# A change to a kernel

A Trainium2 kernel in raw Bass. Each change is traced through the code before it is run; then its result is given, and at the end why.

## The inputs

The reference program's inputs, by name, type and shape:

~~~text
x: float32 [4, 512, 256]
ctx_1024: float32 [4, 1024, 256]
mask_1x1xSxS2_ik0: int32 [1, 1, 512, 1024]
L0_attn_w_qkv: float32 [256, 3072]
L0_attn_w_o: float32 [1024, 256]
L0_attn_log_p: float32 [16, 1, 1]
L0_attn_log_a: float32 [16, 1, 1]
L0_attn_w1: float32 [32, 32]
L0_attn_b1: float32 [32]
L0_attn_w2: float32 [32, 16]
L0_attn_b2: float32 [16]
L0_xattn_Wq: float32 [256, 256]
L0_xattn_Wk: float32 [256, 256]
L0_xattn_Wv: float32 [256, 256]
L0_xattn_Wo: float32 [256, 256]
L0_xattn_bo: float32 [256]
L0_ffn_Wq: float32 [256, 512]
L0_ffn_Wk: float32 [256, 512]
L0_ffn_Ws: float32 [256, 40]
L0_ffn_Wd: float32 [256, 40]
L0_ffn_Wv: float32 [5, 256, 64]
L0_ffn_Wo: float32 [5, 64, 256]
L1_attn_W_qkv: float32 [768, 256]
L1_attn_W_o: float32 [256, 256]
L1_xattn_w_q: float32 [256, 256]
L1_xattn_b_q: float32 [256]
L1_xattn_w_k: float32 [256, 256]
L1_xattn_b_k: float32 [256]
L1_xattn_w_v: float32 [256, 256]
L1_xattn_b_v: float32 [256]
L1_xattn_w_o: float32 [256, 256]
L1_xattn_b_o: float32 [256]
L1_ffn_gate_w: float32 [32, 256]
L1_ffn_gate_bias: float32 [32]
L1_ffn_w_gate: float32 [32, 128, 256]
L1_ffn_w_up: float32 [32, 128, 256]
L1_ffn_w_down: float32 [32, 256, 128]
L1_ffn_sh_gate: float32 [256, 256]
L1_ffn_sh_up: float32 [256, 256]
L1_ffn_sh_down: float32 [256, 256]
~~~

## The kernel

This version passes the check below. Parts that the changes do not touch are left out, as marked.

~~~python
import itertools
import numpy as np
import concourse.bass as bass
from concourse import mybir
from contextlib import ExitStack
F32 = mybir.dt.float32
BF16 = mybir.dt.bfloat16
I32 = mybir.dt.int32
U32 = mybir.dt.uint32
ALU = mybir.AluOpType
ACT = mybir.ActivationFunctionType
AX = mybir.AxisListType
P = 128
B, S, DM = 4, 512, 256
NI = S // P
KD = DM // P
CTX = 1024
BANK = 512
NEG = -1e30
MASKED = -float(2 ** 30)
STAGES = "ABCDEF"
# ... lines 22 to 39 left out
        self.eng, self.sem, self.n = eng, sem, 0
    def link(self, ins):
        self.n += 1
        ins.then_inc(self.sem, 1)
        self.eng.wait_ge(self.sem, self.n)
# ... lines 45 to 50 left out
class Steps:
    def __init__(self, eng, bars, clears):
        self.eng, self.bars, self.clears, self.k = eng, bars, clears, 0
    def end(self):
# ... lines 55 to 60 left out
    def end_round(self, sems=()):
        if self.clears:
            clear_all(self.eng, sems)
        self.end()
        while self.k % NBARS:
            self.end()
class Attn16:
# ... lines 68 to 78 left out
        self.step = 2 if rope else 1
# ... lines 80 to 94 left out
    def bank(self, e):
# ... lines 96 to 108 left out
        return sum(len(self.pairs_at(x)) for x in range(t))
    def slot_order(self):
        ns, lead = self.ns, 4
        rate = 2 * ns // self.half
        tiles = [("s", h, e) for h in range(NH) for e in range(ns)]
        order, ends, at = list(tiles[:2 * ns + lead]), [], 2 * ns + lead
# ... lines 115 to 130 left out
NH = 16
HD = 16
NE, NSH = 32, 2
# ... lines 134 to 143 stand in the diff
CFG = {"B": CB, "D": CD, "E": CE}
QPART = [0, 0, 0, 1, 1, 2]
# ... lines 146 to 148 left out
HEAD_GROUPS = [(0, 2), (2, 2), (4, 4)]
# ... lines 150 to 158 left out
def decoder(nc, io, out, rounds=B):
    ctx = ExitStack()
    with ctx:
        def sb(name, shape, dt=F32):
            return ctx.enter_context(nc.sbuf_tensor(name, shape, dt))
        def sem(name):
            s = ctx.enter_context(nc.semaphore(name))
            counting.append(s)
# ... lines 167 to 173 stand in the diff
        identb = sb("identb", [P, P], BF16)
        caus = sb("caus", [P, P], BF16)
# ... lines 176 to 183 left out
        mv = sb("mv", [P, NI, 2])
        rstd = sb("rstd", [P, NI])
# ... lines 186 to 190 left out
        boE = sb("boE", [P, DM])
        ones = sb("ones_row", [1, P])
# ... lines 193 to 205 stand in the diff
        gateB = sb("gateB", [P, NE])
        rank5 = sb("rank5", [P, 5])
# ... lines 208 to 215 left out
        WCOLS = 3712
        wbuf = sb("wbuf", [P, 2, WCOLS])
        ps = ctx.enter_context(nc.psum_tensor("ps", [P, 8, BANK], F32))
        bars = [ctx.enter_context(nc.semaphore(f"phase{k}")) for k in range(NBARS)]
        setup_loaded = ctx.enter_context(nc.semaphore("setup_loaded"))
        setup_dve = ctx.enter_context(nc.semaphore("setup_dve"))
        setup_pool_sem = ctx.enter_context(nc.semaphore("setup_pool"))
        setup_pe_sem = ctx.enter_context(nc.semaphore("setup_pe"))
        setup_act = ctx.enter_context(nc.semaphore("setup_act"))
        ctx_loaded = sem("ctx_loaded")
        x_stored = ctx.enter_context(nc.semaphore("x_stored"))
        scattered = ctx.enter_context(nc.semaphore("scattered"))
# ... lines 228 to 238 left out
        next_xn = sem("next_xn")
# ... lines 240 to 242 left out
        sm = {}
# ... lines 244 to 247 left out
                    sm[c, n] = sm["B", n] if c == "D" and "B" in STAGES else sem(f"{n}_{c}")
# ... lines 249 to 274 left out
        ORDER = [s for s in "BCDE" if s in STAGES]
        slot_of = {s: n % 2 for n, s in enumerate(ORDER)}
        def W(stage, first, cols):
            return wbuf[:, slot_of[stage], first:first + cols]
        def ln_stats(ch, rows, var, early=()):
# ... lines 280 to 285 left out
            nc.vector.tensor_scalar(mv[:, :, 1], mv[:, :, 1], 1e-5, None, ALU.add).then_inc(var, 1)
        def ln_scaled(dve, ch, rows, powered, n, done, to=xn):
            dve.wait_ge(powered, n + 1)
            ch.link(nc.vector.tensor_tensor(rt[:, :], rstd[:, :], rstd[:, :], ALU.mult))
# ... lines 290 to 296 stand in the diff
        def ln_dve(dve, ch, n, before):
            if before == "A":
                ln_stats(ch, lambda i: x[:, i, :], ln_var, EARLY[before])
                ln_scaled(dve, ch, lambda i: x[:, i, :], ln_pow, n, ln_xn)
                return
            rows = lambda i: y_tile(ps, before, i)
# ... lines 303 to 325 left out
        def keep_warm(count, bank=7):
            for _ in range(count):
                nc.tensor.matmul(ps[:, bank, :], identb[:, :], mneg[:, 0, 0:BANK], start=True, stop=True)
# ... lines 329 to 339 left out
        def a16_sp(sp, c):
# ... lines 341 to 343 left out
            for kind, t, gr in c.moves:
# ... lines 345 to 348 left out
                first, width = HEAD_GROUPS[gr]
# ... lines 350 to 356 left out
        def a16_pe(pe, c, n):
# ... lines 358 to 367 left out
            def project(e):
                kind, t, f = c.tiles[e]
# ... lines 370 to 683 left out
        def spread(ap, axis, shape):
            return ap.unsqueeze(axis).broadcast_to(shape)
# ... lines 686 to 766 left out
                    last = nc.tensor.matmul(ps[:, 5 + x % 3, :], W("C", base + 512 * k, P), xnT[:, k, :],
                                            start=(k == 0), stop=(k == KD - 1))
# ... lines 769 to 909 left out
                    ch.link(nc.gpsimd.tensor_tensor(t, m["at"][:, q % 2, :, :].rearrange("p i (h k) -> p i h k", h=2), pick, ALU.mult))
# ... lines 911 to 916 left out
        def c_dve(dve, ch, n, st):
# ... lines 918 to 948 left out
                return nc.vector.tensor_tensor(m["at"][:, q % 2, i, :].rearrange("p (h k) -> p h k", h=2),
                                               ps[:, 6 + q % 2, i * P:(i + 1) * P].rearrange("p (h k) -> p h k", h=2),
                                               spread(m["rden"][:, i, 2 * q:2 * q + 2], 2, [P, 2, CW]), ALU.mult)
            def picked(q, i):
                shape = [P, CN, 2, CW]
                out = spread(m["at"][:, q % 2, i, :].rearrange("p (h k) -> p h k", h=2), 1, shape)
                pick = spread(m["msk"][:, 1, i * CH + 2 * q:i * CH + 2 * q + 2, :].rearrange("p h e -> p e h"), 3, shape)
                acc = m["ae2"][:, i, :].rearrange("p (e k) -> p e k", e=CN)
# ... lines 957 to 998 left out
            for i in EARLY["C"]:
                dve.wait_ge(g("y_mm"), i + 1)
                last = nc.vector.bn_stats(out=st6[:, i, :], in_=y_tile(ps, "C", i))
            ch.link(last)
            dve.wait_ge(g("y_mm"), NI)
# ... lines 1004 to 1012 stand in the diff
            m["sc"] = sb2("f_sc", [P, NI, NE])
# ... lines 1014 to 1021 left out
            m["gs"] = sb2("f_gs", [P, NI, 8])
# ... lines 1023 to 1043 stand in the diff
            pe.wait_ge(ln_T, n + 1)
            for i in range(NI):
                for k in range(KD):
                    last = nc.tensor.matmul(ps[:, 4, i * NE:(i + 1) * NE], xnT[:, k, i * P:(i + 1) * P], gateW[:, k, :],
# ... lines 1048 to 1079 left out
        def f_act(act, _, n, st):
# ... lines 1081 to 1084 left out
            for e in range(NSH):
                act.wait_ge(g("gu_mm"), e + 1)
                nc.scalar.activation(m["si"][:, e, :], ps[:, e, :], ACT.Silu).then_inc(g("silu"), 1)
            next_act(act, 0, 5)
            next_act(act, 1, 1)
        def f_dve(dve, ch, n, st):
            m = MF
            g = lambda s: sm["F", s]
            f2 = lambda t: m[t][:, :, :]
# ... lines 1094 to 1102 stand in the diff
            ch.link(nc.vector.tensor_tensor(f2("sb"), f2("sc"), spread(gateB[:, :], 1, [P, NI, NE]), ALU.add))
            by4 = m["sb"][:, :, :].rearrange("p i (g e) -> p (i g) e", e=4)
# ... lines 1105 to 1116 left out
            for i in range(NI):
                last = nc.vector.match_replace(m["rp"][:, i, :], m["t8"][:, i, :], m["mb"][:, i, :], -1e30)
# ... lines 1119 to 1125 stand in the diff
            ch.link(nc.vector.tensor_scalar(m["sum"][:, :], m["sum"][:, :], 1e-20, None, ALU.add))
            ch.link(nc.vector.reciprocal(m["sum"][:, :], m["sum"][:, :]))
            ch.link(nc.vector.tensor_tensor(f2("mb"), f2("mb"), spread(m["sum"][:, :], 2, [P, NI, NE]), ALU.mult))
            ch.link(nc.vector.tensor_scalar(weight, f2("mb"), 2.5, None, ALU.mult))
            ln_scaled(dve, ch, lambda i: M1["x"][:, i, :], next_pow, 0, next_xn, m["xnA"])
            dve.wait_ge(g("down"), NSH)
            for h in range(2):
                rows = x[:, 2 * h:2 * h + 2, :]
# ... lines 1134 to 1143 stand in the diff
        def to_slots(pool):
            for i in range(NI):
# ... lines 1146 to 1218 stand in the diff
            def turn_x(b):
                pe.wait_ge(g(f"x_in{b % RX}"), 16 * (b // RX + 1))
# ... lines 1221 to 1227 stand in the diff
                if b >= 2:
                    pe.wait_ge(g("hid"), b - 1)
                for k in range(KD):
                    last = nc.tensor.matmul(ps[:, 2 + b % 2, 0:2 * P], m["xT"][:, b % RT, k, :],
                                            m["W"][:, bass.ds(e, 1), 2 * P * k:2 * P * (k + 1)].rearrange("p o c -> p (o c)"),
                                            start=(k == 0), stop=(k == KD - 1))
                last.then_inc(g("gu_mm"), 1)
            def turn_h(b):
                pe.wait_ge(g("hid"), b + 1)
                if b >= 2:
                    pe.wait_ge(g("ht_up"), b - 1)
                nc.tensor.transpose(ps[:, 4 + b % 2, 0:P], m["h"][:, b % RH, :], ident[:, :]).then_inc(g("ht_mm"), 1)
            def down(b, e):
                pe.wait_ge(g("ht_up"), b + 1)
                if b >= 2:
# ... lines 1243 to 1260 stand in the diff
            g = lambda s: sm["G", s]
            m = MG
            for b in range(-AHEAD_T, NBLOCK):
                t, u = b + AHEAD_T, b + AHEAD_U
                if t < NBLOCK:
                    act.wait_ge(g("xt_mm"), t + 1)
                    if t >= RT:
                        act.wait_ge(g("gu_mm"), t - RT + 1)
                    nc.scalar.activation(m["xT"][:, t % RT, :, :], ps[:, t % 2, 0:DM].rearrange("p (k c) -> p k c", k=KD), ACT.Copy).then_inc(g("xt_up"), 1)
                if b >= 0:
# ... lines 1271 to 1273 left out
                    nc.scalar.activation(m["hT"][:, b % 2, :], ps[:, 4 + b % 2, 0:P], ACT.Copy).then_inc(g("ht_up"), 1)
                if 0 <= u < NBLOCK:
                    act.wait_ge(g("gu_mm"), u + 1)
                    if u >= 2:
                        act.wait_ge(g("hid"), u - 1)
                    nc.scalar.activation(m["si"][:, u % 2, :], ps[:, 2 + u % 2, 0:P], ACT.Silu).then_inc(g("silu"), 1)
        def g_dve(dve):
            g = lambda s: sm["G", s]
# ... lines 1282 to 1336 stand in the diff
                    dve.wait_ge(g("silu"), u + 1)
                    if u >= RH:
# ... lines 1339 to 1357 stand in the diff
        SA_R = [4, 2, 1, 1]
        CH_R = [8, 4, 4, 4]
        CHUNKS = [(i, r) for i in A_TI for r in range(0, AQ, CH_R[i])]
# ... lines 1361 to 1363 left out
        A_UP, A_DOWN, A_TURN = 0, 4, 6
        WARM_EXP, WARM_LOAD = 9, 14
        sk = [nc.dram_tensor(f"scores{i}", (AU * AH, AQ * (i + 1) * P), F32, kind="Internal").ap() for i in range(NI)]
# ... lines 1367 to 1411 left out
        VALUES_AT = [[0, 0], [0, 0, 1, 1], [0, 0, 1, 1, 2, 2, 3, 3], [0, 1, 2, 3, 4, 4, 5, 5]]
        def turn_banks():
            after = [[] for _ in range(NU + 4)]
            for c in range(NCHUNK):
# ... lines 1416 to 1420 left out
                if TILE_END[i] == c:
                    at = [units[-1] + 1 + d for d in VALUES_AT[i]]
# ... lines 1423 to 1434 left out
        first_loaded = ctx.enter_context(nc.semaphore("first_loaded"))
        def load_ctx(sp, b):
            sp.dma_start(ctxT[:, :, :], io["ctxT"][bass.ds(b, 1), :, :].rearrange("o (k p) j -> p (o k) j", p=P)).then_inc(ctx_loaded, 16)
        def a_sp(sp, b, n, st):
            g = lambda s: sm["A", s]
            def store(hq, k):
                i = A_TI[k]
                L = (i + 1) * P
                sp.wait_ge(g("s_up"), NI * hq + k + 1)
                rows = sk[i].rearrange("(u h) (q j) -> h q u j", u=AU, q=AQ)
                for hh in range(4):
                    sp.dma_start(rows[4 * hq + hh], M2["Ss"][i][:, hh * L:(hh + 1) * L]).then_inc(g(f"out{i}"), 16)
            def stored(i):
                sp.wait_ge(g(f"out{i}"), 16 * AH)
            def load(c):
                i, r, R, L = chunk(c)
                if c == 0:
                    sp.dma_start(fin(c)[:, 0:R * L // 2], sk[i][:, r * L:r * L + R * L // 2]).then_inc(g(loaded(c)), 16)
                    sp.dma_start(fin(c)[:, R * L // 2:R * L], sk[i][:, r * L + R * L // 2:(r + R) * L]).then_inc(g("fin_half"), 16)
                else:
                    sp.dma_start(fin(c)[:, 0:R * L], sk[i][:, r * L:(r + R) * L]).then_inc(g(loaded(c)), 16)
# ... lines 1456 to 1563 left out
                        last = nc.tensor.matmul(ps[32 * e:32 * e + 32, A_DOWN + b, 0:w], w2A[rows, :], m["hid"][k % 2][rows, e, 0:w],
                                                start=True, stop=True, tile_position=(64 * b, 32 * e))
# ... lines 1566 to 1624 left out
        def a_act(act, _, n, st):
            g = lambda s: sm["A", s]
            m = M2
            for hq in range(NI):
                for k in range(NI):
                    i = A_TI[k]
                    L = (i + 1) * P
# ... lines 1632 to 1640 left out
            def weights(c):
                _, _, R, L = chunk(c)
# ... lines 1643 to 1661 left out
        def a_dve(dve, ch, n, st):
# ... lines 1663 to 1680 left out
            def refined(k):
# ... lines 1682 to 1685 left out
                for b in range(2):
                    first = q0 + b * R
                    rows = fin(c)[:, first * L:(first + R) * L]
# ... lines 1689 to 1699 left out
            def normal(c):
                _, _, R, L = chunk(c)
# ... lines 1702 to 1708 left out
            for k in range(NU + 4):
# ... lines 1710 to 1715 left out
                for y in range(BANKS_TO[k], BANKS_TO[k + 1]):
                    what, a, b = A_BANKS[y]
                    bank = ps[:, A_TURN + y % 2, :]
                    dve.wait_ge(g("bank_mm"), y + 1)
                    if what == "turn":
                        q, j = A_TURNS[a][b]
                        first = CHUNKS[a][1] + q
# ... lines 1723 to 1752 left out
        def more_dve(dve):
            m = MK
            n = [0]
            def link(ins):
                n[0] += 1
                ins.then_inc(kt_dve, 1)
                dve.wait_ge(kt_dve, n[0])
# ... lines 1760 to 1766 left out
            nc.vector.tensor_scalar(m["kt"][:, :], m["kt"][:, :], m["e"][:, 0:1], None, ALU.mult).then_inc(kt_ready, 1)
            dve.wait_ge(kt_ready, 1)
# ... lines 1769 to 1775 stand in the diff
            m = MK
# ... lines 1777 to 1787 left out
        SETUP_MORE.update(sp=more_sp, pool=more_pool, dve=more_dve, act=more_act)
# ... lines 1789 to 1842 left out
        def setup_scalar(act):
            act.wait_ge(setup_pe_sem, 1)
            nc.scalar.activation(live[:, :], ps[:, 0, :], ACT.Copy).then_inc(setup_act, 1)
# ... lines 1846 to 1848 left out
        def load_weights(sp, s):
            sp.dma_start(W(s, 0, WIDTH[s]), io["w" + s]).then_inc(w_loaded[s], 16)
        @block.sync
# ... lines 1852 to 1874 stand in the diff
                    if s == "A":
                        sp.sem_clear(x_stored)
# ... lines 1877 to 1883 stand in the diff
            st = Steps(pool, bars, False)
            setup_pool(pool)
            for _ in range(SETUP_PHASES):
                st.end()
# ... lines 1888 to 1973 left out
def lay_out_more(d, a, ktiles):
# ... lines 1975 to 1992 left out
    for stage, blocks in (("wB", 4), ("wD", 8), ("wE", 4)):
# ... lines 1994 to 2005 left out
    d["k_minus"] = np.full(16 * 1024, 0xBF80, np.uint16)
    d["w1A"], d["w2A"] = w1.reshape(2, P, 64).transpose(1, 0, 2).reshape(P, P), w2.reshape(P, 32)
    d["b1A"] = np.tile(a["L0_attn_b1"], 4).reshape(P, 1)
# ... lines 2009 to 2016 stand in the diff
    d["ahead"] = np.where(off < 0, np.float32(NEG), np.float32(0))
# ... lines 2018 to 2045 left out
def kernel(**inputs):
# ... lines 2047 to 2050 left out
    arrays, io = {}, {}
    for name, a in lay_out(inputs).items():
        arrays[f"in_{name}"] = a
        io[name] = nc.dram_tensor(f"in_{name}", a.shape, _mybir.dt.from_np(a.dtype), kind="ExternalInput").ap()
# ... lines 2055 to 2058 left out
~~~

## The check

Each version is built for the chip and then run in the instruction-level simulator with its race detector on. The run must end, and the outputs must be finite and agree with the reference within bounds. A version can fail by a data race, a semaphore race, a deadlock, NaN or inf, wrong values, a read of memory that it has not written, or a refusal by the build. The simulator fills memory that was never written with NaN and refuses most reads of bytes that still belong to an earlier tile.

## Change 1, to the kernel above

~~~diff
--- before.py
+++ after.py
@@ -134,10 +134,15 @@
 WARM_LN, WARM_T, WARM_STACK = 22, 6, 3
 WARM_ROUND, WARM_CLEAR = 12, 8
 WARM_HEAD, WARM_ROW = 4, 3
+WARM_BLOCKS = 40
 TOPK = 8
 TOKENS = B * S
 ROOM = TOKENS + P
 NBLOCK = (TOKENS * TOPK + NE * (P - 1)) // P
+NFULL = -(-((TOKENS - S) * TOPK - NE * (P - 1)) // P)
+ROW = DM + 1 + NE + 1
+NACC = 4
+GROWN = S + P
 CB = Attn16("B", CTX, False, False, False, True)
 CD = Attn16("D", S, True, False, True, False)
 CE = Attn16("E", CTX, False, True, False, True)
@@ -167,7 +172,7 @@
             return s
         counting = []
         x = sb("x", [P, NI, DM])
-        xn = sb("xn", [P, NI, DM])
+        xn = sb("xn", [P, NI, ROW])
         xnT = sb("xnT", [P, KD, S])
         ctxT = sb("ctxT", [P, KD, CTX])
         ident = sb("ident", [P, P])
@@ -193,13 +198,12 @@
         bqE = sb("bqE", [P, 2])
         bkE = sb("bkE", [P, 2])
         tri = sb("tri", [P, 8, 8])
-        moeC = sb("moeC", [P, NE + 18])
+        moeC = sb("moeC", [P, 3 * NE + 18 + NI])
         earlierb = sb("earlierb", [P, P], BF16)
         onesb = sb("onesb", [P, P], BF16)
         taken = sb("taken", [P, NE])
-        hist = sb("hist", [P, 2, B * NI, NE])
+        before_last = sb("before_last", [P, NE])
         slot8 = sb("slot8", [P, NI, TOPK], U32)
-        rows8 = sb("rows8", [P, B * NI, TOPK], U32)
         table = sb("table", [P, 2, 2], I32)
         ends = sb("ends", [P, NE], I32)
         gateW = sb("gateW", [P, KD, NE])
@@ -290,7 +294,7 @@
             ch.link(nc.vector.scalar_tensor_tensor(out=rt[:, :], in0=rt[:, :], scalar=-0.5, in1=mv[:, :, 1], op0=ALU.mult, op1=ALU.mult))
             ch.link(nc.vector.scalar_tensor_tensor(out=rstd[:, :], in0=rt[:, :], scalar=1.5, in1=rstd[:, :], op0=ALU.add, op1=ALU.mult))
             for i in range(NI):
-                nc.vector.tensor_scalar(to[:, i, :], rows(i), mv[:, i, 0:1], rstd[:, i:i + 1],
+                nc.vector.tensor_scalar(to[:, i, 0:DM], rows(i), mv[:, i, 0:1], rstd[:, i:i + 1],
                                         ALU.subtract, ALU.mult).then_inc(done, 1)
         def add_residual(stage, i, start):
             nc.tensor.matmul(y_tile(ps, stage, i), ident[:, :], x[:, i, :], start=start, stop=False, skip_group_check=(stage != "C"))
@@ -1004,9 +1008,9 @@
         EXTRA["C"] = dict(pe=c_pe, act=c_act, dve=c_dve, pool=c_pool, sp=lambda *a: None)
         named("F", "lg_mm", "lg_exp", "chosen", "rank_mm", "slots", "gu_mm", "silu", "gu", "down")
         w_in = [sem(f"w_in{e}_F") for e in range(NSH)]
-        slot_rows = nc.dram_tensor("slot_rows", (NE * ROOM, DM), F32, kind="Internal").ap()
-        block_out = nc.dram_tensor("block_out", (NBLOCK * P, DM), F32, kind="Internal").ap()
-        x_kept_rows = nc.dram_tensor("x_kept_rows", (B, S, DM), F32, kind="Internal").ap()
+        slot_rows = nc.dram_tensor("slot_rows", (NE * ROOM + P, ROW), F32, kind="Internal").ap()
+        sums = [nc.dram_tensor(f"sums{r}", (ROOM, DM), F32, kind="Internal").ap() for r in range(NACC)]
+        padded, zeroed, experts_in = setup_loaded, setup_act, setup_dve
         def f_mem(sb2):
             m = {}
             m["w"] = sb2("f_w", [P, NSH, 3 * DM])
@@ -1023,21 +1027,30 @@
             m["gm"] = sb2("f_gm", [P, NI, 8])
             m["sum"] = sb2("f_sum", [P, NI])
             m["cb"] = sb2("f_cb", [P, NI, NE], BF16)
+            m["key"] = sb2("f_key", [P, NI, NE])
             m["si"] = sb2("f_si", [P, 2, S])
             m["gu"] = sb2("f_gu", [P, 2, S])
             m["xnA"] = sb2("f_xnA", [P, NI, DM])
             return m
         MF = scope(f_mem)
         ahead = sem("ahead")
-        def load_ahead(sp, b, signal):
+        ahead_x = sem("ahead_x")
+        def load_next_x(sp, b, signal):
             sp.dma_start(M1["x"][:, :, :], io["x"][bass.ds(b, 1), :, :].rearrange("o (t p) d -> p (o t) d", p=P)).then_inc(signal, 16)
+        def load_ahead(sp, b, x_signal, signal):
+            load_next_x(sp, b, x_signal)
             sp.dma_start(M1["w"][:, :, :], io["wA"].rearrange("(k p) c -> p k c", p=P)).then_inc(signal, 16)
             sp.dma_start(M1["wo"][:, :, :], io["woA"].rearrange("(k p) c -> p k c", p=P)).then_inc(signal, 16)
-        def f_sp(sp, b, *_):
+        def f_sp(sp, b, last):
             for e in range(NSH):
                 sp.dma_start(MF["w"][:, e, :], io["wF"][e]).then_inc(w_in[e], 16)
-            load_ahead(sp, b + 1, ahead)
-            sp.wait_ge(ahead, 3 * 16)
+            if last:
+                load_next_x(sp, b + 1, ahead_x)
+                load_experts(sp, [e for e in range(NE) if e not in LATE])
+            else:
+                load_ahead(sp, b + 1, ahead_x, ahead)
+                sp.wait_ge(ahead, 2 * 16)
+            sp.wait_ge(ahead_x, 16)
         def f_pe(pe, _, n, st):
             m = MF
             g = lambda s: sm["F", s]
@@ -1094,9 +1107,8 @@
             def product(e):
                 dve.wait_ge(g("silu"), e + 1)
                 nc.vector.tensor_tensor(m["gu"][:, e, :], m["si"][:, e, :], ps[:, 2 + e, :], ALU.mult).then_inc(g("gu"), 1)
-            for r in range(B - 1):
-                ch.link(nc.vector.tensor_copy(hist[:, :, NI * r:NI * (r + 1), :], hist[:, :, NI * (r + 1):NI * (r + 2), :]))
-            key, weight = hist[:, 0, NI * (B - 1):NI * B, :], hist[:, 1, NI * (B - 1):NI * B, :]
+            key, weight = f2("key"), xn[:, :, DM + 1:DM + 1 + NE]
+            nc.vector.tensor_scalar(xn[:, :, DM], xn[:, :, DM], S * 1.0, None, ALU.add)
             dve.wait_ge(g("lg_exp"), 1)
             ch.link(nc.vector.tensor_scalar(f2("sc"), f2("sc"), 1.0, None, ALU.add))
             ch.link(nc.vector.reciprocal(f2("sc"), f2("sc")))
@@ -1119,7 +1131,7 @@
             ch.link(last)
             ch.link(nc.vector.tensor_tensor(f2("rp"), f2("rp"), f2("mb"), ALU.is_lt))
             nc.vector.tensor_copy(m["cb"][:, :, :], f2("rp")).then_inc(g("chosen"), 1)
-            dve.wait_ge(ahead, 3 * 16)
+            dve.wait_ge(ahead_x, 16)
             ln_stats(ch, lambda i: M1["x"][:, i, :], next_var)
             ch.link(nc.vector.tensor_tensor(f2("mb"), f2("rp"), f2("sc"), ALU.mult))
             ch.link(nc.vector.tensor_reduce(m["sum"][:, :], f2("mb"), AX.X, ALU.add))
@@ -1134,10 +1146,12 @@
                 nc.vector.tensor_tensor(rows, rows, ps[:, 6 + h, :].rearrange("p (i c) -> p i c", i=2), ALU.add)
             dve.wait_ge(g("rank_mm"), 1)
             ch.link(nc.vector.tensor_tensor(key, ps[:, 4, 0:NI * NE].rearrange("p (i e) -> p i e", i=NI), spread(taken[:, :], 1, [P, NI, NE]), ALU.add))
+            ch.link(nc.vector.tensor_copy(before_last[:, :], taken[:, :]))
             ch.link(nc.vector.tensor_tensor(taken[:, :], taken[:, :], ps[:, 4, NI * NE:(NI + 1) * NE], ALU.add))
+            nc.vector.tensor_scalar(ends[:, :], taken[:, :], -1.0, None, ALU.add)
             ch.link(nc.vector.tensor_tensor(key, key, f2("rp"), ALU.mult))
             for i in range(NI):
-                last = nc.vector.max(m["p8"][:, i, :], hist[:, 0, NI * (B - 1) + i, :])
+                last = nc.vector.max(m["p8"][:, i, :], m["key"][:, i, :])
             ch.link(last)
             ch.link(nc.vector.tensor_scalar(slot8[:, :, :], m["p8"][:, :, :], -1.0, None, ALU.add))
         EXTRA["F"] = dict(pe=f_pe, act=f_act, dve=f_dve, pool=lambda pool, *_: next_pool(pool), sp=f_sp)
@@ -1146,73 +1160,80 @@
                 for k in range(TOPK):
                     nc.gpsimd.indirect_dma_start(out=slot_rows, out_offset=bass.IndirectOffsetOnAxis(ap=slot8[:, i, k:k + 1], axis=0),
                                                  in_=xn[:, i, :], in_offset=None).then_inc(scattered, 16)
-        top8, weight8 = (ctxT[:, 0, 128 * k:128 * k + 128].rearrange("p (t k) -> p t k", k=TOPK) for k in range(2))
-        scratch = ctxT[:, 1, 0:22 * NE + 8]
-        zeros = ctxT[:, 0, 256:256 + DM]
-        RX, RT, RH, RY, RG = 4, 3, 3, 4, 8
+        RX, RT, RH, RY = 9, 3, 3, 24
         NT = B * NI
         AHEAD_T, AHEAD_U = 3, 2
+        XSLOTS = NI * DM // ROW
+        LATE = (0, 1, 2, 3, 4, 19, 20)
         def g_mem(sb2):
             m = {}
-            m["W"] = sb2("g_W", [P, NE, 3 * DM])
-            m["xb"] = sb2("g_xb", [P, RX, DM])
+            m["xb"] = sb2("g_xb", [P, RX - XSLOTS, ROW])
             m["xT"] = sb2("g_xT", [P, RT, KD, P])
             m["si"] = sb2("g_si", [P, 2, P])
             m["h"] = sb2("g_h", [P, RH, P])
             m["hT"] = sb2("g_hT", [P, 2, P])
-            m["y"] = sb2("g_y", [P, RY, DM])
+            m["W"] = sb2("g_W", [P, NE, 3 * DM])
             return m
         MG = scope(g_mem)
-        flat = MG["W"][:, :, :].rearrange("p e c -> p (e c)")
-        MG["back"] = flat[:, 0:RG * TOPK * DM].rearrange("p (t k c) -> p t k c", t=RG, k=TOPK)
-        MG["acc"] = wbuf[:, :, :].rearrange("p a c -> p (a c)")[:, 0:NT * DM].rearrange("p (t c) -> p t c", t=NT)
-        moe_signals = ("ends", "padded", "tables", "kept_in", "W_in", *(f"x_in{r}" for r in range(RX)), "xt_mm", "xt_up", "gu_mm", "silu", "hid", "ht_mm", "ht_up", "y_mm", "y_up",
-              *(f"y_out{r}" for r in range(RY)), "rows8", *(f"back{r}" for r in range(RG)), "summed", "stored")
+        MG["sum"] = MG["W"][:, :, :].rearrange("p e c -> p (e c)")[:, 0:NACC * NT * DM].rearrange("p (r t c) -> p r t c", r=NACC, t=NT)
+        MG["y"] = wbuf[:, :, :].rearrange("p a c -> p (a c)")[:, 0:RY * DM].rearrange("p (r c) -> p r c", r=RY)
+        token = ctxT[:, 0, 0:RY].bitcast(U32)
+        scratch = ctxT[:, 1, :]
+        x_flat = x[:, :, :].rearrange("p i d -> p (i d)")
+        moe_signals = ("tables", "late_in", *(f"x_in{r}" for r in range(RX)), "xt_mm", "xt_up", "gu_mm", "silu", "hid", "ht_mm", "ht_up", "y_mm", "y_up",
+                       *(f"added{r}" for r in range(NACC)), *(f"sums_in{q}" for q in range(B)), "summed", "stored")
         sm.update({("G", signal): s for signal, s in zip(moe_signals, [s for (stage, _), s in list(sm.items()) if stage in "CE"])})
-        def y_stored(e):
-            return [sum(1 for b in range(NBLOCK) if b % RY == r) * 16 for r in range(RY)][e]
+        def x_block(b):
+            r = b % RX
+            return x_flat[:, r * ROW:(r + 1) * ROW] if r < XSLOTS else MG["xb"][:, r - XSLOTS, :]
+        def x_rows(b):
+            return sums[0][0:TOKENS, :].rearrange("(b t p) d -> p b t d", p=P, t=NI)[:, bass.ds(b, 1), :, :].rearrange("p o t d -> p (o t) d")
+        def load_experts(sp, group):
+            for e in group:
+                sp.dma_start(MG["W"][:, e, :], io["wF"][NSH + e]).then_inc(sm["G", "late_in"] if e in LATE else experts_in, 16)
+        def zero_sums(sp):
+            sp.dma_start(sums[0][TOKENS:ROOM, :], io["nil"][TOKENS:ROOM, :]).then_inc(zeroed, 16)
+            for r in range(1, NACC):
+                sp.dma_start(sums[r], io["nil"]).then_inc(zeroed, 16)
+        def pad_experts(sp):
+            sp.dma_start(slot_rows[NE * ROOM:NE * ROOM + P, :], io["padrows"][0:P, :]).then_inc(padded, 16)
+            for e in range(NE):
+                end = sp.value_load(ends[0:1, e:e + 1], min_val=ROOM * e, max_val=ROOM * e + TOKENS - S)
+                sp.dma_start(slot_rows[bass.ds(end, GROWN), :], io["padrows"]).then_inc(padded, 16)
         def g_sp(sp):
             g = lambda s: sm["G", s]
             m = MG
-            for q in range(8):
-                sp.dma_start(m["W"][:, 4 * q:4 * q + 4, :], io["wF"][NSH + 4 * q:NSH + 4 * q + 4].rearrange("e p c -> p e c")).then_inc(g("W_in"), 16)
+            load_experts(sp, LATE)
+            sp.wait_ge(padded, 16 * (NE + 1))
             sp.wait_ge(x_stored, 16)
-            sp.dma_start(m["acc"], x_kept_rows.rearrange("b (t p) d -> p (b t) d", p=P)).then_inc(g("kept_in"), 16)
-            sp.wait_ge(g("ends"), 1)
-            for e in range(NE):
-                end = sp.value_load(ends[0:1, e:e + 1], min_val=ROOM * e, max_val=ROOM * e + TOKENS)
-                sp.dma_start(slot_rows[bass.ds(end, P), :], zeros[:, :]).then_inc(g("padded"), 16)
             sp.wait_ge(g("tables"), 1)
-            sp.wait_ge(scattered, 16 * B * NI * TOPK)
-            sp.wait_ge(g("padded"), 16 * NE)
             by_block = slot_rows.rearrange("(a p) d -> a p d", p=P)
-            def load(b):
+            for b in range(NBLOCK):
+                if b == NFULL:
+                    sp.wait_ge(scattered, 16 * B * NI * TOPK)
                 if b >= RX:
-                    sp.wait_ge(g("xt_mm"), b - RX + 1)
-                first = sp.value_load(table[b % P:b % P + 1, 1, b // P:b // P + 1], min_val=0, max_val=NE * ROOM // P - 1)
-                sp.dma_start(m["xb"][:, b % RX, :], by_block[bass.ds(first, 1), :, :].rearrange("o p d -> p (o d)")).then_inc(g(f"x_in{b % RX}"), 16)
-            for b in range(RX):
-                load(b)
-            for b in range(NBLOCK):
-                if b + RX < NBLOCK:
-                    load(b + RX)
-                sp.wait_ge(g("y_up"), b + 1)
-                sp.dma_start(block_out[b * P:(b + 1) * P, :], m["y"][:, b % RY, :]).then_inc(g(f"y_out{b % RY}"), 16)
-            for t in range(NT):
-                sp.wait_ge(g("summed"), t + 1)
-                sp.dma_start(out[t // NI, t % NI * P:(t % NI + 1) * P, :], m["acc"][:, t, :]).then_inc(g("stored"), 16)
-            sp.wait_ge(g("stored"), 16 * NT)
+                    sp.wait_ge(g("y_up"), b - RX + 1)
+                at = sp.value_load(table[b % P:b % P + 1, 1, b // P:b // P + 1], min_val=0, max_val=NE * ROOM // P)
+                sp.dma_start(x_block(b), by_block[bass.ds(at, 1), :, :].rearrange("o p d -> p (o d)")).then_inc(g(f"x_in{b % RX}"), 16)
+            for r in range(NACC):
+                sp.wait_ge(g(f"added{r}"), 16 * len(range(r, NBLOCK, NACC)))
+            for q in range(B):
+                for r in range(NACC):
+                    sp.dma_start(m["sum"][:, r, NI * q:NI * (q + 1), :], sums[r][S * q:S * (q + 1), :].rearrange("(t p) d -> p t d", p=P)).then_inc(g(f"sums_in{q}"), 16)
+            for q in range(B):
+                sp.wait_ge(g("summed"), q + 1)
+                sp.dma_start(out[q].rearrange("(t p) d -> p t d", p=P), m["sum"][:, 0, NI * q:NI * (q + 1), :]).then_inc(g("stored"), 16)
+            sp.wait_ge(g("stored"), 16 * B)
         def g_pool(pool):
             g = lambda s: sm["G", s]
-            pool.wait_ge(g("rows8"), 1)
-            for r in range(RY):
-                pool.wait_ge(g(f"y_out{r}"), y_stored(r))
-            for t in range(NT):
-                if t >= RG:
-                    pool.wait_ge(g("summed"), t - RG + 1)
-                for k in range(TOPK):
-                    nc.gpsimd.indirect_dma_start(out=MG["back"][:, t % RG, k, :], out_offset=None, in_=block_out,
-                                                 in_offset=bass.IndirectOffsetOnAxis(ap=rows8[:, t, k:k + 1], axis=0)).then_inc(g(f"back{t % RG}"), 16)
+            pool.wait_ge(x_stored, 16)
+            pool.wait_ge(zeroed, 16 * NACC)
+            for b in range(NBLOCK):
+                pool.wait_ge(g("y_up"), b + 1)
+                if b >= NACC:
+                    pool.wait_ge(g(f"added{b % NACC}"), 16 * (b // NACC))
+                nc.gpsimd.indirect_dma_start(out=sums[b % NACC], out_offset=bass.IndirectOffsetOnAxis(ap=token[:, b % RY:b % RY + 1], axis=0),
+                                             in_=MG["y"][:, b % RY, :], in_offset=None, compute_op=ALU.add).then_inc(g(f"added{b % NACC}"), 16)
         def g_pe(pe):
             g = lambda s: sm["G", s]
             m = MG
@@ -1221,7 +1242,7 @@
                 if b >= 2:
                     pe.wait_ge(g("xt_up"), b - 1)
                 for k in range(KD):
-                    last = nc.tensor.transpose(ps[:, b % 2, k * P:(k + 1) * P], m["xb"][:, b % RX, k * P:(k + 1) * P], ident[:, :])
+                    last = nc.tensor.transpose(ps[:, b % 2, k * P:(k + 1) * P], x_block(b)[:, k * P:(k + 1) * P], ident[:, :])
                 last.then_inc(g("xt_mm"), 1)
             def up(b, e):
                 pe.wait_ge(g("xt_up"), b + 1)
@@ -1243,18 +1264,23 @@
                     pe.wait_ge(g("y_up"), b - 1)
                 nc.tensor.matmul(ps[:, 6 + b % 2, 0:DM], m["hT"][:, b % 2, :], m["W"][:, bass.ds(e, 1), 2 * DM:3 * DM].rearrange("p o c -> p (o c)"),
                                  start=True, stop=True).then_inc(g("y_mm"), 1)
-            expert = {}
-            pe.wait_ge(g("W_in"), 8 * 16)
+            def expert_of(b):
+                return pe.value_load(table[b % P:b % P + 1, 0, b // P:b // P + 1], min_val=0, max_val=NE - 1)
+            keep_warm(WARM_BLOCKS, bank=0)
+            pe.wait_ge(experts_in, 16 * (NE - len(LATE)))
+            pe.wait_ge(g("late_in"), 16 * len(LATE))
             pe.wait_ge(g("tables"), 1)
+            expert = {0: expert_of(0)}
             for b in range(-AHEAD_T, NBLOCK):
-                if b + AHEAD_T < NBLOCK:
-                    turn_x(b + AHEAD_T)
+                t, u = b + AHEAD_T, b + AHEAD_U
+                if t < NBLOCK:
+                    turn_x(t)
                 if b >= 0:
                     turn_h(b)
-                if 0 <= b + AHEAD_U < NBLOCK:
-                    u = b + AHEAD_U
-                    expert[u] = pe.value_load(table[u % P:u % P + 1, 0, u // P:u // P + 1], min_val=0, max_val=NE - 1)
+                if 0 <= u < NBLOCK:
                     up(u, expert[u])
+                    if u + 1 < NBLOCK:
+                        expert[u + 1] = expert_of(u + 1)
                 if b >= 0:
                     down(b, expert.pop(b))
         def g_act(act):
@@ -1282,55 +1308,43 @@
             m = MG
             ch = Chain(dve, dve_chain)
             w = scratch
-            counts, blocks, run = w[:, 0:NE], w[:, NE:2 * NE], [w[:, 2 * NE:3 * NE], w[:, 3 * NE:4 * NE]]
-            first, shift = w[:, 4 * NE:5 * NE], w[:, 5 * NE:6 * NE]
-            full = w[:, 6 * NE:22 * NE].rearrange("p (e k) -> p e k", e=NE)
-            past = w[:, 6 * NE:8 * NE].rearrange("p (c e) -> p c e", c=2)
-            own, begun, at, top = (w[:, 22 * NE + 2 * k:22 * NE + 2 * k + 2] for k in range(4))
-            nc.vector.memset(zeros, 0.0)
-            nc.vector.tensor_scalar(ends[:, :], taken[:, :], -1.0, None, ALU.add).then_inc(g("ends"), 1)
-            ch.link(nc.vector.tensor_tensor(counts, taken[:, :], moeC[:, 0:NE], ALU.subtract))
-            ch.link(nc.vector.tensor_tensor(full, spread(counts, 2, [P, NE, 16]), spread(moeC[:, NE:NE + 16], 1, [P, NE, 16]), ALU.is_gt))
-            ch.link(nc.vector.tensor_reduce(blocks, full, AX.X, ALU.add))
-            before = blocks
-            for n, step in enumerate((1, 2, 4, 8, 16)):
+            had, has = w[:, 0:NE], w[:, NE:2 * NE]
+            size, start, onward = (w[:, 2 * NE * k:2 * NE * (k + 1)] for k in (1, 2, 3))
+            run = [w[:, 2 * NE * k:2 * NE * (k + 1)] for k in (4, 5)]
+            full = w[:, 12 * NE:28 * NE].rearrange("p (e k) -> p e k", e=NE)
+            past = w[:, 12 * NE:16 * NE].rearrange("p (c e) -> p c e", c=2)
+            part, at, second = (w[:, 28 * NE + 2 * k:28 * NE + 2 * k + 2] for k in range(3))
+            steps16 = spread(moeC[:, NE:NE + 16], 1, [P, NE, 16])
+            number = moeC[:, NE + 16:NE + 18]
+            nc.vector.tensor_tensor(had, before_last[:, :], moeC[:, 0:NE], ALU.subtract)
+            ch.link(nc.vector.tensor_tensor(has, taken[:, :], moeC[:, 0:NE], ALU.subtract))
+            ch.link(nc.vector.tensor_scalar(had, had, P - 0.5, None, ALU.subtract))
+            ch.link(nc.vector.tensor_tensor(full, spread(had, 2, [P, NE, 16]), steps16, ALU.is_gt))
+            ch.link(nc.vector.tensor_reduce(size[:, 0:NE], full, AX.X, ALU.add))
+            ch.link(nc.vector.tensor_tensor(full, spread(has, 2, [P, NE, 16]), steps16, ALU.is_gt))
+            ch.link(nc.vector.tensor_reduce(size[:, NE:2 * NE], full, AX.X, ALU.add))
+            nc.vector.tensor_copy(start[:, 0:NE], moeC[:, NE + 18 + NI:2 * NE + 18 + NI])
+            nc.vector.tensor_tensor(start[:, NE:2 * NE], moeC[:, NE + 18 + NI:2 * NE + 18 + NI], size[:, 0:NE], ALU.add)
+            ch.link(nc.vector.tensor_tensor(size[:, NE:2 * NE], size[:, NE:2 * NE], size[:, 0:NE], ALU.subtract))
+            ch.link(nc.vector.tensor_scalar(onward[:, 2 * NE - 1:2 * NE], start[:, 2 * NE - 1:2 * NE], -1.0, NE * ROOM / P, ALU.mult, ALU.add))
+            ch.link(nc.vector.tensor_tensor(onward[:, 0:2 * NE - 1], start[:, 1:2 * NE], start[:, 0:2 * NE - 1], ALU.subtract))
+            ch.link(nc.vector.tensor_tensor(onward, onward, size, ALU.subtract))
+            before = size
+            for n, step in enumerate((1, 2, 4, 8, 16, 32)):
                 into = run[n % 2]
                 nc.vector.tensor_copy(into[:, 0:step], before[:, 0:step])
-                ch.link(nc.vector.tensor_tensor(into[:, step:NE], before[:, step:NE], before[:, 0:NE - step], ALU.add))
+                ch.link(nc.vector.tensor_tensor(into[:, step:2 * NE], before[:, step:2 * NE], before[:, 0:2 * NE - step], ALU.add))
                 before = into
-            upto = before
-            ch.link(nc.vector.tensor_tensor(past, spread(upto, 1, [P, 2, NE]), spread(moeC[:, NE + 16:NE + 18], 2, [P, 2, NE]), ALU.is_le))
-            ch.link(nc.vector.tensor_reduce(own, past, AX.X, ALU.add))
-            ch.link(nc.vector.tensor_scalar(own, own, NE - 1.0, None, ALU.min))
-            ch.link(nc.vector.tensor_tensor(past, past, spread(blocks, 1, [P, 2, NE]), ALU.mult))
-            ch.link(nc.vector.tensor_reduce(begun, past, AX.X, ALU.add))
-            ch.link(nc.vector.tensor_tensor(at, moeC[:, NE + 16:NE + 18], begun, ALU.subtract))
-            ch.link(nc.vector.scalar_tensor_tensor(out=at, in0=own, scalar=ROOM // P * 1.0, in1=at, op0=ALU.mult, op1=ALU.add))
-            ch.link(nc.vector.tensor_scalar(full[:, 0, :], moeC[:, NE:NE + 16], P - 0.5, None, ALU.add))
-            ch.link(nc.vector.tensor_tensor(full[:, 1, :], spread(counts[:, NE - 1], 1, [P, 16]), full[:, 0, :], ALU.is_gt))
-            ch.link(nc.vector.tensor_reduce(top[:, 0:1], full[:, 1, :], AX.X, ALU.add))
-            ch.link(nc.vector.tensor_scalar(top[:, 0:1], top[:, 0:1], (NE - 1.0) * (ROOM // P), None, ALU.add))
-            nc.vector.tensor_copy(table[:, 0, :], own)
-            nc.vector.tensor_scalar(table[:, 1, :], at, top[:, 0:1], None, ALU.min).then_inc(g("tables"), 1)
-            ch.link(nc.vector.tensor_tensor(first, upto, blocks, ALU.subtract))
-            ch.link(nc.vector.scalar_tensor_tensor(out=shift, in0=first, scalar=P * 1.0, in1=moeC[:, 0:NE], op0=ALU.mult, op1=ALU.subtract))
-            ch.link(nc.vector.tensor_scalar(shift, shift, 1.0, None, ALU.add))
-            key, weight = hist[:, 0, :, :], hist[:, 1, :, :]
-            moved = xnT[:, :, :].rearrange("p k c -> p (k c)")
-            to = moved[:, 0:NT * NE].rearrange("p (t e) -> p t e", t=NT)
-            ch.link(nc.vector.tensor_tensor(to, key, spread(shift, 1, [P, NT, NE]), ALU.add))
-            ch.link(nc.vector.scalar_tensor_tensor(out=key, in0=key, scalar=0.5, in1=to, op0=ALU.is_gt, op1=ALU.mult))
-            for t in range(NT):
-                last = nc.vector.max(top8[:, t, :], hist[:, 0, t, :])
-            ch.link(last)
-            nc.vector.tensor_scalar(rows8[:, :, :], top8[:, :, :], -1.0, None, ALU.add).then_inc(g("rows8"), 1)
-            for q in range(B):
-                tiles = slice(NI * q, NI * (q + 1))
-                shape = [P, NI, TOPK, NE]
-                same = moved.rearrange("p (t k e) -> p t k e", t=NI, k=TOPK)
-                ch.link(nc.vector.tensor_tensor(same, spread(hist[:, 0, tiles, :], 2, shape), spread(top8[:, tiles, :], 3, shape), ALU.is_equal))
-                ch.link(nc.vector.tensor_tensor(same, same, spread(hist[:, 1, tiles, :], 2, shape), ALU.mult))
-                ch.link(nc.vector.tensor_reduce(weight8[:, tiles, :], same, AX.X, ALU.add))
+            ch.link(nc.vector.tensor_tensor(past, spread(before, 1, [P, 2, 2 * NE]), spread(number, 2, [P, 2, 2 * NE]), ALU.is_le))
+            ch.link(nc.vector.tensor_reduce(part, past, AX.X, ALU.add))
+            ch.link(nc.vector.tensor_tensor(past, past, spread(onward, 1, [P, 2, 2 * NE]), ALU.mult))
+            ch.link(nc.vector.tensor_reduce(at, past, AX.X, ALU.add))
+            nc.vector.tensor_scalar(second, part, NE - 0.5, -1.0 * NE, ALU.is_gt, ALU.mult)
+            ch.link(nc.vector.tensor_tensor(at, at, number, ALU.add))
+            ch.link(nc.vector.tensor_tensor(part, part, second, ALU.add))
+            nc.vector.tensor_scalar(table[:, 0, :], part, NE - 1.0, None, ALU.min)
+            nc.vector.tensor_scalar(table[:, 1, :], at, NE * ROOM / P, None, ALU.min).then_inc(g("tables"), 1)
+            dve.wait_ge(g("tables"), 1)
             for b in range(-AHEAD_U, NBLOCK):
                 u = b + AHEAD_U
                 if u < NBLOCK:
@@ -1339,19 +1353,18 @@
                         dve.wait_ge(g("ht_mm"), u - RH + 1)
                     nc.vector.tensor_tensor(m["h"][:, u % RH, :], m["si"][:, u % 2, :], ps[:, 2 + u % 2, P:2 * P], ALU.mult).then_inc(g("hid"), 1)
                 if b >= 0:
+                    e = dve.value_load(table[b % P:b % P + 1, 0, b // P:b // P + 1], min_val=0, max_val=NE - 1)
+                    if b >= RY:
+                        dve.wait_ge(g(f"added{b % NACC}"), 16 * (b // NACC - RY // NACC + 1))
                     dve.wait_ge(g("y_mm"), b + 1)
-                    if b >= RY:
-                        dve.wait_ge(g(f"y_out{b % RY}"), 16 * (b // RY))
-                    nc.vector.tensor_copy(m["y"][:, b % RY, :], ps[:, 6 + b % 2, 0:DM]).then_inc(g("y_up"), 1)
-            dve.wait_ge(g("kept_in"), 16)
-            for t in range(NT):
-                dve.wait_ge(g(f"back{t % RG}"), 16 * TOPK * (t // RG + 1))
-                for k in range(TOPK):
-                    ins = nc.vector.scalar_tensor_tensor(out=m["acc"][:, t, :], in0=m["back"][:, t % RG, k, :], scalar=weight8[:, t, k:k + 1],
-                                                         in1=m["acc"][:, t, :], op0=ALU.mult, op1=ALU.add)
-                    if k < TOPK - 1:
-                        ch.link(ins)
-                ins.then_inc(g("summed"), 1)
+                    nc.vector.tensor_copy(token[:, b % RY:b % RY + 1], x_block(b)[:, DM:DM + 1])
+                    nc.vector.tensor_scalar(m["y"][:, b % RY, :], ps[:, 6 + b % 2, 0:DM], x_block(b)[:, bass.ds(e + (DM + 1), 1)], None, ALU.mult).then_inc(g("y_up"), 1)
+            for q in range(B):
+                tiles = slice(NI * q, NI * (q + 1))
+                dve.wait_ge(g(f"sums_in{q}"), 16 * NACC)
+                nc.vector.tensor_tensor(m["sum"][:, 2, tiles, :], m["sum"][:, 2, tiles, :], m["sum"][:, 3, tiles, :], ALU.add)
+                ch.link(nc.vector.tensor_tensor(m["sum"][:, 0, tiles, :], m["sum"][:, 0, tiles, :], m["sum"][:, 1, tiles, :], ALU.add))
+                nc.vector.tensor_tensor(m["sum"][:, 0, tiles, :], m["sum"][:, 0, tiles, :], m["sum"][:, 2, tiles, :], ALU.add).then_inc(g("summed"), 1)
         AH, AW = 16, 64
         AQ, AU = 16, 8
         A_TI = list(range(NI))[::-1]
@@ -1769,7 +1782,8 @@
             nc.vector.scalar_tensor_tensor(out=biasA[:, :], in0=m["kt"][:, :], scalar=m["b2"][:, 0:1], in1=m["ahead"][:, :],
                                            op0=ALU.add, op1=ALU.add)
             nc.vector.memset(onesb[:, :], 1.0)
-            nc.vector.memset(hist[:, :, :, :], 0.0)
+            nc.vector.memset(xn[:, :, DM + 1:ROW], 0.0)
+            nc.vector.tensor_copy(xn[:, :, DM], moeC[:, NE + 18:NE + 18 + NI])
             nc.vector.tensor_copy(earlierb[:, :], m["tri"][:, :])
             nc.vector.tensor_copy(taken[:, :], moeC[:, 0:NE])
         def more_act(act):
@@ -1852,23 +1866,28 @@
         def _(sp):
             st = Steps(sp, bars, True)
             setup_sp(sp)
-            load_ahead(sp, 0, first_loaded)
+            load_ahead(sp, 0, first_loaded, first_loaded)
             sp.wait_ge(first_loaded, 3 * 16)
             for _ in range(SETUP_PHASES):
                 st.end()
             st.end()
-            st.end_round(counting)
+            st.end_round(counting + [padded, zeroed, experts_in])
             done_by_now = [ctx_loaded, *x_biased.values(), *w_loaded.values(), *(a for (stage, _), a in sm.items() if stage != STAGES[-1])]
-            with sp.Fori(0, rounds) as b:
-                if ORDER:
-                    load_weights(sp, ORDER[0])
+            def one_round(b, last):
+                load_weights(sp, ORDER[0])
                 for n, s in enumerate(STAGES):
                     if s in CFG:
                         a16_sp(sp, CFG[s])
+                    elif s == "F":
+                        f_sp(sp, b, last)
                     else:
                         EXTRA[s]["sp"](sp, b, n, st)
                     if s in ORDER and ORDER.index(s) + 1 < len(ORDER):
                         load_weights(sp, ORDER[ORDER.index(s) + 1])
+                    if last and s == "C":
+                        zero_sums(sp)
+                    if last and s == "E":
+                        pad_experts(sp)
                     if s == STAGES[-1]:
                         clear_all(sp, done_by_now)
                     st.end()
@@ -1877,7 +1896,10 @@
                     if s == "B":
                         clear_all(sp, [sem_b for (stage, _), sem_b in sm.items() if stage == "B"])
                 st.end_round([s for s in counting if s not in done_by_now])
-                sp.dma_start(x_kept_rows[bass.ds(b, 1), :, :].rearrange("o (t p) d -> p (o t) d", p=P), x[:, :, :]).then_inc(x_stored, 16)
+                sp.dma_start(x_rows(b), x[:, :, :]).then_inc(x_stored, 16)
+            with sp.Fori(0, rounds - 1) as b:
+                one_round(b, False)
+            one_round(rounds - 1, True)
             g_sp(sp)
         @block.gpsimd
         def _(pool):
@@ -2009,8 +2031,15 @@
     d["lp"], d["la"], d["b2"] = (np.tile(a["L0_attn_" + n].reshape(-1), 8).reshape(P, 1) for n in ("log_p", "log_a", "b2"))
     d["cosA"], d["sinA"] = rope_half_tables()
     part = np.arange(P)[:, None]
-    d["moeC"] = np.tile(np.concatenate([np.arange(NE) * ROOM + 1, np.arange(16) * P, [0, 0]]), (P, 1)).astype(np.float32)
-    d["moeC"][:, NE + 16:] = part + P * np.arange(2)
+    d["moeC"] = np.zeros((P, 3 * NE + 18 + NI), np.float32)
+    d["moeC"][:, 0:NE] = np.arange(NE) * ROOM + 1
+    d["moeC"][:, NE:NE + 16] = np.arange(16) * P
+    d["moeC"][:, NE + 16:NE + 18] = part + P * np.arange(2)
+    d["moeC"][:, NE + 18:NE + 18 + NI] = part + P * np.arange(NI) - S
+    d["moeC"][:, NE + 18 + NI:] = np.tile(np.arange(NE) * (ROOM // P), 2)
+    d["padrows"] = np.zeros((GROWN, ROW), np.float32)
+    d["padrows"][:, DM] = TOKENS + np.arange(GROWN) % P
+    d["nil"] = np.zeros((ROOM, DM), np.float32)
     d["tri"] = (part < np.arange(P)).astype(np.float32)
     off = 504 + part // 16 - np.arange(632)[None, :]
     d["dist"] = np.abs(off).astype(np.float32)
~~~

### Trace

1. Hunks in order.
- Constants: ROW = 256+1+32+1 = 290, ROOM = 2176, GROWN = 640, NACC = 4.
- `xn` widens to 290 columns. `moeC` widens, `hist` and `rows8` go, `before_last` comes. `ln_scaled` writes columns 0:DM only.
- `slot_rows` gains a spare block and wider rows. Four `sums` tensors replace `block_out` and `x_kept_rows`. `padded`, `zeroed`, `experts_in` reuse setup semaphores.
- F: `key` is a buffer, `weight` lies in `xn`, `ends` is written every round, and `ahead` splits off `ahead_x`.
- G: new slots over `x`, `xb`, `wbuf`, `ctxT`; new SP, Pool, PE and DVE loops; new tables.
- Setup: `xn` columns 256 to 289 are initialised.
- SP: the last round is peeled, with `zero_sums` after C and `pad_experts` after E.
- Host: `moeC`, `padrows`, `nil`.

2. Space. Persistent memory loses `hist` (1024 floats) and `rows8` (128), against +136 for `xn`, about +68 for `moeC` and +32. G was 28288 floats. It is now 6·290+768+256+384+256+24576 = 27980. F grows by 128 floats but stays far below G. `y` needs 24·256 = 6144 of 7424 in `wbuf`. `scratch` needs 28·32+6 = 902 of 1024. `sum` needs 16384 of W's 24576. All fit.

3. Semaphore names. `moe_signals` has 2+9+9+4+4+2 = 30 entries against 33 before, so the zip still covers them. C and E signals are cleared by `clear_all(sp, done_by_now)` in F, ahead of a barrier. The three reused setup semaphores are cleared by `st.end_round(counting + [padded, zeroed, experts_in])`, after a `st.end()`. `x_stored` is cleared at A of each round, so 16 in G means the last store.

4. Who writes the new columns of `xn`? Column 256 starts as p + 128i − 512, and `S * 1.0` is added each round, giving 0.. in round 0 and 1536.. in round 3. Columns 257 to 288 carry the weights, column 289 is the zero from setup. The earlier scatter's reads must end before F writes them. What protects the LN writes of `xn` is in left-out lines, and LN comes earlier in the round.

5. Table arithmetic. `had` − 127.5 > 128k counts floor(had/128). `has` > 128k counts ceil(has/128). The second part has size ceil − floor and starts at 17e + floor. `onward` telescopes, so the block at number n in part k is start_k + (n − earlier sizes). Past the end it is 544 + excess, clipped to 544, which is the spare block; `by_block` has 545 entries. Part 64 gives 64−32 = 32, clipped to 31. The six scan steps cover 64 entries. Correct.

6. NFULL = ceil((12288−4064)/128) = 65. The sum of floors is at least 64.25, hence 65, so blocks 0..64 are earlier full blocks. The load at b == 65 first waits `scattered` for 16·4·4·8 = 2048.

7. G rings. Block 9 goes to slot 0 after `y_up` ≥ 1. DVE is the last reader of block 0, after `y_mm`, which follows PE's transpose. Slots 0..2 lie over `x`, and SP has waited `x_stored`. At b = 24, y slot 0 needs `added0` ≥ 16·(6−6+1) = 16, which is block 0's add. At b = 158 it waits `added2` ≥ 16·(39−6+1) = 544, block 134's add. The token slot shares that guard. Pool's add for b = 4 waits `added0` ≥ 16, so accumulates into one tensor never overlap, as the DMA page of the Trainium skill demands.

8. Duplicate destinations inside one accumulate? Real tokens of one expert are distinct, and pad tokens are 2048 + r mod 128 over consecutive rows, also distinct. The spare block has 128 distinct ones. `zeroed` reaches 4·16 and Pool waits `16 * NACC`. The `sums[0]` body is the x store, waited by `x_stored`.

9. Overlay of experts. W starts at about 3404 floats. LATE 0..4 ends at about 7244, and F's visible buffers fit below it; 19 and 20 span about 17996..19532, presumably M1's `x`. The offsets of M1 are left out. `m["sum"]` over W is loaded after all `added` waits, which imply every `down` ended. Nothing is found here.

10. PE: `keep_warm` on bank 0 precedes the first transpose on the same engine, and a barrier precedes G. DVE's `value_load` of the table follows `dve.wait_ge(g("tables"), 1)`. The final sums have a link for rows 0 and in-order writes for row 2; the last add reads `sum[:,2]`, written one op before the linked one, whose completion closes it.

11. Pads. After E of round 3, SP reads `ends`, set in F of round 2, and issues `sp.dma_start(slot_rows[bass.ds(end, GROWN), :], io["padrows"])` for 32 experts. An expert with 400 tokens so far gets rows 400..1039 overwritten. The last round's `to_slots` writes rows from 400 upward, up to 911. These are the same bytes, where the old pads began after the final tokens and were disjoint. So pads must land before that scatter. Who waits for them?

12. The only wait on `padded` is `sp.wait_ge(padded, 16 * (NE + 1))` in `g_sp`, after the round. `f_sp` waits `ahead_x` only. The following `st.end()` calls show that SP issued the pads, not that they landed. The Pool block is untouched by this change, so it holds no wait on the pads' new count.

13. Could `ahead_x` close it? The x load is issued later on the same queue with 128 partitions, hence 16 engines, and the skill's DMA page says an engine's semaphore write lands after its earlier writes. That favours silicon. The same page says to wait on the first DMA's own semaphore and that placing both on one queue is not a substitute. A detector that orders a DMA only by its own increment sees pad and scatter writes to the same rows unordered.

14. Forecast. The riskiest access is the pad write against the last round's scatter. Nothing printed waits on its semaphore in between, while tables, rings and counts close. A data race on `slot_rows` is expected. A pass remains possible if queue order is credited.

Verdict before the run: it fails with a data race (chance of passing: 50 in 100).

### Result

The version passed the check. It also gave the right result on a Trainium2 chip.

## Why change 1 passed

A near version failed with a data race:

~~~text
RaceCondition: Single-core race (core 0)
WRITE(f_xnA) without proper synchronization with prior op WRITE(g_W) that updates setup_dve to 16, but this WRITE only waited on setup_dve >= 0 since its last clear or decrement (8 increments before that are not counted). The prior op is SDMA packets on HWDGE queue of SP (qSPDynamicHW) engines 0,1,2,3,4,5,6,7,8,9,10,11,12,13,14,15 (#1296 on engine 0).
Prior Instruction I-1375 :  SP DMACopy out=[dt.float32@g_W_set+3072:[[24576, 128], [1, 768]]] in=[dt.float32@in_wF_set+589824:[[768, 128], [1, 768]]] queue=qSPDynamicHW mode=Copy oob_is_err=True cce_op=AluOpType.bypass single_packet=False ant_dge_precooked=True  update:S[setup_dve]+=16
[cut]
~~~

From that version to this one:

~~~diff
--- before.py
+++ after.py
@@ -1165,5 +1165,5 @@
         AHEAD_T, AHEAD_U = 3, 2
         XSLOTS = NI * DM // ROW
-        LATE = (0, 1, 2, 3, 18, 19, 20)
+        LATE = (0, 1, 2, 3, 4, 19, 20)
         def g_mem(sb2):
             m = {}
~~~

The tight place is expert weights loaded while F still runs. In the last round `f_sp` calls `load_experts(sp, [e for e in range(NE) if e not in LATE])`, and nothing in F waits on `experts_in`. Each such slot of `g_W` must therefore miss every F buffer still in use.

The near version's message names `g_W_set+3072` and source offset 589824. These are 4·768 and 6·128·768, so expert 4, loaded from `io["wF"][NSH + 4]`. Its semaphore `setup_dve` is `experts_in`. The DVE writes `f_xnA` in the same columns with no wait on it.

`LATE = (0, 1, 2, 3, 4, 19, 20)` moves expert 4 to `load_experts(sp, LATE)` in `g_sp`, after the round. Expert 18 becomes early and shows no overlap in the passing run. PE waits for both groups.

The pads are also ordered. `load_next_x` follows them on SP's queue, and both spread over 16 engines. By the Trainium skill's DMA page, the semaphore write lands only after every earlier write from that SDMA engine. `sp.wait_ge(ahead_x, 16)` therefore covers the pads before SP's `st.end()`. That rule comes from a skill page; that disjoint placement decides the expert loads comes from the code and message.

The trace in hindsight. The forecast was wrong. Step 13 found the right order and then discarded it. It assumed that a detector credits a DMA only through its own increment, which nothing printed supports. Each pad is one contiguous run, which splits 16 ways, and the x load has 128 partitions, so k is 16 for each. The full 16 on `ahead_x` thus covers the pads on every engine. The page's refusal to let a shared queue stand in for a wait concerns a case with no completion wait, whereas SP does wait here. Step 12's "they landed" gap closes the same way.

Step 9 visited the real risk but passed over it with "presumably" and "fit below it". It computed that `LATE` 0..4 ends at about 7244 without asking which F buffer needs slot 4, or noting that the early loads carry no wait inside F. The recounts of steps 2, 3, 6 and 7 hold: 27980 floats, 30 signals against 33, 65 full blocks, and waits of 16 and 544.

To carry over. When loads are hoisted into a stage whose scratch they overlay, compare each slot's column range with every buffer still live. When a later DMA on the same HWDGE queue is waited in full, check that it uses every engine of the earlier ones before calling them unordered.
